# A change to a kernel

A Trainium2 kernel in raw Bass. Each change is traced through the code before it is run; then its result is given, and at the end why.

## The inputs

From the reference program:

~~~python
kernel_name = 'mk_gnn_resnorm_d2_gnn_r32_e14e48'
~~~

The reference program's inputs, by name, type and shape:

~~~text
x: float32 [3125, 64]
src: int32 [100000]
dst: int32 [100000]
edge_attr_3: float32 [100000, 3]
edge_weight1: float32 [100000, 1]
L0_gnn_Wi: float32 [128, 64]
L0_gnn_bi: float32 [128]
L0_gnn_Wq: float32 [4, 128, 128]
L0_gnn_bq: float32 [4, 128]
L0_gnn_Wk: float32 [4, 128, 128]
L0_gnn_bk: float32 [4, 128]
L0_gnn_Wv: float32 [4, 128, 128]
L0_gnn_bv: float32 [4, 128]
L0_gnn_Ws: float32 [4, 128, 128]
L0_gnn_bs: float32 [4, 128]
L0_gnn_Wbeta: float32 [4, 1, 384]
L0_gnn_ln_g: float32 [4, 128]
L0_gnn_ln_b: float32 [4, 128]
L0_gnn_W1: float32 [4, 512, 128]
L0_gnn_b1: float32 [4, 512]
L0_gnn_W2: float32 [4, 128, 512]
L0_gnn_b2: float32 [4, 128]
L0_gnn_Wo: float32 [64, 128]
L0_gnn_bo: float32 [64]
L1_gnn_mw1: float32 [144, 128]
L1_gnn_mb1: float32 [128]
L1_gnn_mw2: float32 [128, 64]
L1_gnn_mb2: float32 [64]
L1_gnn_uw1: float32 [128, 64]
L1_gnn_ub1: float32 [64]
L1_gnn_uw2: float32 [64, 64]
L1_gnn_ub2: float32 [64]
L1_gnn_ln_g: float32 [64]
L1_gnn_ln_b: float32 [64]
~~~

## The kernel

This version passes the check below. Parts that the changes do not touch are left out, as marked.

~~~python
from contextlib import ExitStack
import numpy as np
import concourse.bass as bass
from concourse import mybir
F32 = mybir.dt.float32
BF16 = mybir.dt.bfloat16
I32 = mybir.dt.int32
ALU = mybir.AluOpType
ACT = mybir.ActivationFunctionType
X = mybir.AxisListType.X
P = 128
N = 3125
E = 100000
L = 4
HEADS, DH = 8, 16
HID = HEADS * DH
NB = -(-N // P)
NPAD = NB * P
TILES = -(-E // P) + 2
PLACES = -(-E // P) + NB - 1
CH = 16
RING = 4
CHUNKS = -(-PLACES // CH)
V = CHUNKS * CH
VC = -(-V // P)
FULL, REM = CHUNKS // RING, CHUNKS % RING
G = 4
NG = CH // G
VW = DH + 1
KVW = HID + HEADS * VW
BW = 5
NI = NB // BW
NT = -(-NB // 4)
GW = BW * P
GA = BW * HEADS * VW
HALF = GW // 2
BIG = 1.0e30
RW = P + 4
SPAN = TILES
HEAD = 512
NEAR = RING
ROUNDS = 4
LAST_PLACES = PLACES - (CHUNKS - 1) * CH
LAST_NG = -(-LAST_PLACES // G)
START = (RING - 1) * NG + 1
NBASIS = 16
STACK = P // NBASIS
QS, BAND = 2 * HID, KVW
VEC0_W = 3 * HID
VEC1 = {"bo": 0, "mb1": 64, "mb2": 192, "ub1": 256, "ub2": 320, "g": 384, "b": 448}
# ... lines 51 to 57 stand in the diff
LAST_HALVES = -(-LAST_PLACES // (CH // 2))
assert PARTS[LAST_PARTS[-1]][1] == LAST_PLACES and len(LAST_PARTS) > 1
assert LAST_HALVES == 1 and LAST_PARTS[0] in WITHIN and LAST_NG > 1
assert NB % BW == 0 and REM > 1 and FULL % ROUNDS == 0
def build_program(nc, a, out):
    with ExitStack() as ctx:
        def sb(name, shape, dt=F32):
            return ctx.enter_context(nc.sbuf_tensor(name, shape, dt))
        def sem(name):
            return ctx.enter_context(nc.semaphore(name))
        def sems(name, n):
            return [sem(f"{name}{k}") for k in range(n)]
        bank = [ctx.enter_context(nc.psum_tensor(f"bank{k}", [P, 512], F32)) for k in range(8)]
# ... lines 71 to 84 left out
        miss = sb("miss", [P, 1])
        spread = sb("spread", [3 * NG, NG, P], BF16)
# ... lines 87 to 93 left out
        acc = sb("acc", [P, NB, HEADS * VW])
# ... lines 95 to 109 left out
        vec0 = sb("vec0", [P, VEC0_W])
        vec_qs = sb("vec_qs", [P, QS])
        vec_kv = sb("vec_kv", [P, KVW])
        vec1 = sb("vec1", [P, VEC1_W])
# ... lines 114 to 121 stand in the diff
        oh = sb("oh", [P, 2, CH, P])
        ohT = sb("ohT", [P, 2, G, P])
        alpha = sb("alpha", [P, HEADS, CH])
        rcol = sb("rcol", [P, 2])
# ... lines 126 to 137 left out
        scale = sb("scale", [P, HEADS])
# ... lines 139 to 142 left out
        def node_tile(width):
            s = at[0]
            at[0] += width
            assert at[0] <= RING * CH * KVW
# ... lines 147 to 150 left out
        zT = [node_tile(GW) for _ in range(2)]
        assert at[0] <= CH * KVW
        kvst = rows_of(NB, KVW)
        assert at[0] >= (2 * CH + LAST_PLACES) * KVW
        g1 = [node_tile(4 * GW).rearrange("p (f k) -> p f k", f=4) for _ in range(2)][::-1]
        oh_f = oh[:, :, :, :].rearrange("p a c k -> p (a c k)")
# ... lines 157 to 164 stand in the diff
        m_2T, u_1b, mb2_rows, ub1_col = fin[:, 0:P], fin[:, P:P + 64], fin[:, P + 64:P + 64 + XW], fin[:, FIN_W - 1:FIN_W]
# ... lines 166 to 172 stand in the diff
        w02, w12 = sb("w02", [P, P]), sb("w12", [P, P])
        logit = sb("logit", [P, 3, NB])
        beta = sb("beta", [P, NB])
        waste = oh[:, 1, 0:BW, :]
        st = [sb(f"st{k}", [P, BW]) for k in range(7)]
        su_f = flat_slots[:, 0:TILES]
        su_i = flat_slots[:, TILES:2 * TILES].bitcast(I32)
        su_o = flat_slots[:, 2 * TILES:3 * TILES]
# ... lines 181 to 202 left out
        spread_f = flat_slots[0:3 * NG, 14000:14000 + NG * P].rearrange("p (j e) -> p j e", j=NG)
# ... lines 204 to 207 left out
        ld_const, ld_count, ld_rows, ld_layer, ld_dst = sem("ld_const"), sem("ld_count"), sem("ld_rows"), sem("ld_layer"), sem("ld_dst")
        su_step, su_count, su_idx, su_rows = sem("su_step"), sem("su_count"), sem("su_idx"), sem("su_rows")
        su_flat, su_prev, su_rst, su_tabs = sem("su_flat"), sem("su_prev"), sem("su_rst"), sem("su_tabs")
        su_turn, su_turned, su_taken = sem("su_turn"), sem("su_turned"), sem("su_taken")
        su_len, su_rstd, su_dstd = sem("su_len"), sem("su_rstd"), sem("su_dstd")
        su_blk, su_blocks = sem("su_blk"), sem("su_blocks")
        su_terms, su_termsd, terms_in = sem("su_terms"), sem("su_termsd"), sems("terms_in", RING)
        in_ps, in_act, s_ps, q_ev, h_ev = sem("in_ps"), sem("in_act"), sem("s_ps"), sem("q_ev"), sem("h_ev")
        ld_q, ld_kv, f2_ps, su_far = sem("ld_q"), sem("ld_kv"), sem("f2_ps"), sem("su_far")
        wo_ps, wo_ev, x_new = sem("wo_ps"), sem("wo_ev"), sem("x_new")
        sums_ready, deviations_ready, x_sums, x_devs = sem("sums_ready"), sem("deviations_ready"), sem("x_sums"), sem("x_devs")
        x_dev = sb("x_dev", [P, BW])
        x_ps, x_out, src_ps, dst_ps, pair_q, pair_s = sem("x_ps"), sem("x_out"), sem("src_ps"), sem("dst_ps"), sem("pair_q"), sem("pair_s")
        r_ps = sem("r_ps")
        t_in, t_ps, t_out = sem("t_in"), sem("t_ps"), sem("t_out")
        ffn_ps, ffn_act = sem("ffn_ps"), sem("ffn_act")
        composed, composed_kept = sem("composed"), sem("composed_kept")
# ... lines 225 to 230 stand in the diff
        idx_in = sems("idx_in", RING)
        kv_in = [sems(f"kv_in{k}_", NG) for k in range(RING)]
        slot_free = [sems(f"slot_free{k}_", NG) for k in range(RING)]
        oh_far = sem("oh_far")
        oh_made, sq_spread, ohT_made, q_spread = sem("oh_made"), sem("sq_spread"), sem("ohT_made"), sem("q_spread")
        spread_used, alpha_done, alpha_turned = sem("spread_used"), sem("alpha_done"), sem("alpha_turned")
        rcol_done, fwd_one, bwd_one = sem("rcol_done"), sem("fwd_one"), sem("bwd_one")
        rows_turned, rows_copied, carry_set = sem("rows_turned"), sem("rows_copied"), sem("carry_set")
        carries_packed = sem("carries_packed")
        f_done, b_done, cols_turned, cols_copied = sem("f_done"), sem("b_done"), sem("cols_turned"), sem("cols_copied")
        gap_done, shift_done, shift_spread, scale_done = sem("gap_done"), sem("shift_done"), sem("shift_spread"), sem("scale_done")
        fwd_two, bwd_two, max_done, arg_done = sem("fwd_two"), sem("bwd_two"), sem("max_done"), sem("arg_done")
        ex_done, ex_turned, w_done = sem("ex_done"), sem("ex_turned"), sem("w_done")
        acc_scaled, acc_done, part_ps = sem("acc_scaled"), sem("acc_done"), sem("part_ps")
        len_in, sq_done, rbf_done, ld_basis = sems("len_in", 2), sem("sq_done"), sem("rbf_done"), sem("ld_basis")
        silu_done, one_set = sem("silu_done"), sem("one_set")
        out_ready, out_sent = sem("out_ready"), sem("out_sent")
        counted = [sums_ready, deviations_ready, x_sums, x_devs, in_ps, in_act, s_ps, q_ev, h_ev, f2_ps, wo_ps, wo_ev, x_new, x_ps, x_out, src_ps, dst_ps, r_ps, pair_q, pair_s, a_ev, a_ps, acc_done, part_ps, acc_scaled, acc_zero, act_ans, act_req,
# ... lines 249 to 255 stand in the diff
                   t_out, t_ps, w_done,
                   *[s for ring in slot_free for s in ring]]
        def is_last(i, k):
            return isinstance(i, int) and i == FULL and k == REM - 1
        def groups_of(i, k):
            return LAST_NG if is_last(i, k) else NG
        def counts_for(j, groups):
            return NG - j if j == groups - 1 else 1
        def turn_of(l, i, k, j=0):
            return l * (FULL + (k < REM - 1 or (k == REM - 1 and j < LAST_NG))) + i
        def after(l, i, k):
            return turn_of(l, i + (k + 1) // RING, (k + 1) % RING)
# ... lines 268 to 274 left out
        def bcl(ap, n):
            return ap.unsqueeze(len(ap.shape)).to_broadcast([*ap.shape, n])
# ... lines 277 to 283 left out
        def _(sp):
            sp.dma_start(su_i, a["dst_t"].rearrange("t e -> (t e)").rearrange("(p t) -> p t", p=P)).then_inc(ld_dst, 16)
            for dst, name in ((iota[:, :], "iota"), (place[:, :], "place"), (ident[:, :], "ident")):
                sp.dma_start(dst, a[name]).then_inc(ld_count, 16)
            for dst, name in ((w_i[:, :], "w_i"), (b_i[:, :], "b_i"), (xT, "xT")):
# ... lines 289 to 296 stand in the diff
                c = RING * i + k
                sp.wait_ge(spread_used, START + NG * (l * CHUNKS + c - RING + 1))
                load_indices(k, c)
            def load_indices(k, c):
# ... lines 301 to 304 left out
            def load_terms(k, c):
                sp.dma_start(terms[:, k, :], flat_rel[:, bass.ds(c * CH * P, CH * P)].rearrange("f (j x) -> f j x", j=NG))\
# ... lines 307 to 324 left out
            def stage_first(l):
                sp.wait_ge(spread_used, START + NG * CHUNKS * l)
# ... lines 327 to 393 left out
            for i in range(NI - 1):
                sp.wait_ge(out_ready, START + i + 1)
                sp.dma_start(out[i * GW:(i + 1) * GW, :].rearrange("(b p) k -> p b k", p=P), out_rows[i]).then_inc(out_sent, 16)
# ... lines 397 to 403 left out
        def _(pool):
# ... lines 405 to 407 left out
            for c in range(VC):
                pool.indirect_dma_start(row_sets[:, c, :], None, a["edge_t"],
                                        bass.IndirectOffsetOnAxis(ap=vti[:, c:c + 1], axis=0)).then_inc(su_rows, 16)
# ... lines 411 to 433 left out
            def gather_rest(l, table, width):
                for k in range(REM):
                    gather_chunk(k, turn_of(l, FULL, k), l, table, width, min(CH, PLACES - (RING * FULL + k) * CH))
            with pool.Fori(0, L) as l:
                with pool.Fori(0, FULL) as i:
                    for k in range(RING):
                        gather_chunk(k, turn_of(l, i, k), l, kv_table, KVW)
                gather_rest(l, kv_table, KVW)
            with pool.Fori(0, FULL) as i:
                for k in range(RING):
                    gather_chunk(k, turn_of(L, i, k), L, src_table, HID)
            gather_rest(L, src_table, HID)
            def root(sums, out, nth):
                pool.wait_ge(var_ans, START + 2 * nth)
# ... lines 448 to 453 stand in the diff
        @block.scalar
        def _(act):
            def turned_onehots(g, j, groups=NG):
                act.wait_ge(sq_spread, START + NG * g + j + 1)
                act.wait_ge(q_spread, START + NG * g + max(j - 1, 0))
                act.activation(ohT[:, j % 2, :, :].rearrange("p a b -> p (a b)"), bank[j % 2][:, :], ACT.Relu,
                               bias=miss[:, 0:1], scale=-1.0).then_inc(ohT_made, counts_for(j, groups))
            def onehots(l, g, k, prior, halves):
                act.wait_ge(acc_done, START + CH * (l * CHUNKS + prior))
                for half in range(halves):
                    skipped = 2 - halves if half == halves - 1 else 0
                    for t in range(half * CH // 2, (half + 1) * CH // 2):
                        act.activation(oh[:, k % 2, t, :], iota[:, :], ACT.Abs, bias=rel_e[:, bass.ds((prior + 1) * CH + t, 1)],
                                       scale=-1.0).then_inc(oh_far, 1 + (skipped * CH // 2 if t == (half + 1) * CH // 2 - 1 else 0))
                    tiles = oh[:, k % 2, half * CH // 2:(half + 1) * CH // 2, :]
                    act.wait_ge(oh_far, START + CH * (l * (CHUNKS - 1) + prior) + (half + 1) * CH // 2)
                    act.activation(tiles, tiles, ACT.Relu, bias=1.0, scale=-1.0).then_inc(oh_made, 1 + skipped)
            def attend_step(l, i, k, ahead):
# ... lines 472 to 490 left out
                act.activation(scale[:, :], bank[5][:, 8:16], ACT.Exp, scale=0.25).then_inc(scale_done, 1)
                act.wait_ge(arg_done, START + g + 1)
                act.wait_ge(ex_turned, START + g)
                act.activation(ex[:, :], bwd[:, :], ACT.Exp, scale=0.25).then_inc(ex_done, 1)
# ... lines 495 to 498 left out
            def load_lengths(c, k):
                act.wait_ge(q_spread, START + NG * (L * CHUNKS + c - 1))
                act.dma_start(rbf[:, k % 2, :, :],
                              flat_len[bass.ds(c * CH * P, CH * P)].rearrange("(q je) -> q je", q=STACK).unsqueeze(1)
                              .to_broadcast([STACK, NBASIS, CH // STACK * P])).then_inc(len_in[k % 2], 16)
            def distances(nth, c, k):
                act.wait_ge(len_in[k % 2], 16 * nth)
                act.activation(rbf[:, k % 2, :, :], rbf[:, k % 2, :, :], ACT.Square, bias=centers[:, 0:1]).then_inc(sq_done, 1)
            def basis(c, k):
                act.wait_ge(sq_done, START + c + 1)
                act.activation(rbf[:, k % 2, :, :], rbf[:, k % 2, :, :], ACT.Exp, scale=RBF_SCALE).then_inc(rbf_done, 1)
            def message_step(i, k, ahead):
                c = RING * i + k
                g = L * CHUNKS + c
                if ahead:
                    load_lengths(c + 1, k + 1)
                    distances(RING // 2 * i + (k + 1) // 2 + 1, c + 1, k + 1)
                groups = groups_of(i, k)
                for j in range(groups):
                    silu(g, k, j, groups)
                    if j + 2 < groups:
                        turned_onehots(g, j + 2, groups)
                if ahead:
                    for j in range(2):
                        turned_onehots(g + 1, j, groups_of(i, k + 1))
                    basis(c + 1, k + 1)
            def silu(g, k, j, groups):
                act.wait_ge(spread_used, START + NG * g + j + 1)
                s = slots[:, k, j * G:(j + 1) * G, HID:2 * HID]
                act.activation(s, s, ACT.Silu).then_inc(silu_done, counts_for(j, groups))
# ... lines 529 to 551 left out
            def normed(l, i):
# ... lines 553 to 555 left out
                act.activation(zT[i % 2][:, 0:4 * P], bank[0][:, :], ACT.Identity, bias=cols[:, 5:6],
                               scale=cols[:, 4:5]).then_inc(t_out, 1)
                act.activation(zT[i % 2][:, 4 * P:GW], bank[1][:, 0:P], ACT.Identity, bias=cols[:, 5:6],
                               scale=cols[:, 4:5]).then_inc(t_out, 1)
            def feed(l, i):
                for k in range(8):
                    f, s = k // 2, k % 2
                    act.wait_ge(ffn_ps, START + 8 * (NI * l + i) + k + 1)
                    act.activation(g1[i % 2][:, f, s * HALF:(s + 1) * HALF], bank[k % 4][:, 0:HALF], ACT.Gelu,
                                   bias=cols[:, f:f + 1]).then_inc(ffn_act, 1)
            def turned_x(i):
                act.wait_ge(x_ps, START + i + 1)
                act.copy(xT_flag[:, i * GW:i * GW + 4 * P], bank[0][0:XW, :]).then_inc(x_out, 1)
                act.copy(xT_flag[:, i * GW + 4 * P:(i + 1) * GW], bank[1][0:XW, 0:P]).then_inc(x_out, 1)
# ... lines 570 to 573 left out
            def layer(l, last):
# ... lines 575 to 604 left out
                        sources(i - 2)
                if last:
                    for i in (NI - 2, NI - 1):
                        x_deviations(i)
# ... lines 609 to 615 stand in the diff
            load_lengths(0, 0)
            distances(1, 0, 0)
            basis(0, 0)
            turned_onehots(L * CHUNKS, 0)
            turned_onehots(L * CHUNKS, 1)
# ... lines 621 to 641 stand in the diff
                pe.wait_ge(terms_in[k], 16 * (turn + 1))
                pe.wait_ge(ohT_made, START + NG * g + max(j - 1, 0))
                pe.matmul(bank[j % 2][:, :], spread[:, j, :], terms[:, k, :], start=True, stop=True)\
                    .then_inc(sq_spread, counts_for(j, groups))
            def rows(g, k, j, blocks, basis=None, groups=NG):
                pe.wait_ge(ohT_made, START + NG * g + j + 1)
                pe.wait_ge(spread_used, START + NG * g + max(j - 1, 0))
                for t in range(G):
                    o = bank[2 + j % 2][:, t * P:(t + 1) * P]
                    mm = pe.matmul(o, ohT[:, j % 2, t, :], qs[:, blocks[j * G + t], 0:HID],
                                   start=True, stop=basis is None)
                    if basis is not None:
                        q, half = (j * G + t) // (CH // STACK), (j * G + t) % (CH // STACK)
                        mm = pe.matmul(o, rbf[:, k % 2, half, :], m_1c[:, q, :],
                                       start=False, stop=True)
                mm.then_inc(q_spread, counts_for(j, groups))
            def add_up(g, k, j, width, done, base, last=False):
                pe.wait_ge(done, START + NG * base + j + 1)
                pe.wait_ge(oh_made, START + 2 * g + j // 2 + 1)
                parts = LAST_PARTS if last else range(len(PARTS))
                for t in range(j * G, min((j + 1) * G, PARTS[parts[-1]][1])):
                    part = next(m for m in parts if PARTS[m][0] <= t < PARTS[m][1])
                    first, end = PARTS[part]
                    if t == first:
                        pe.wait_ge(acc_done, START + CH * g + (PARTS[part - 2][1] if part > 1 else PARTS[part - 2][1] - CH))
                    o = (t - first) * HEADS * VW
                    mm = pe.matmul(bank[6 + part % 2][:, o:o + width], oh[:, k % 2, t, :], slots[:, k, t, HID:HID + width],
                                   start=True, stop=True)
                    if t % G == G - 1 or (last and t == LAST_PLACES - 1):
                        mm.then_inc(slot_free[k][j], 1)
                    elif t == end - 1:
                        mm.then_inc(part_ps, len(WITHIN) if last else 1)
# ... lines 674 to 676 left out
            def block_numbers(c):
                return loaded(c, mybir.EngineType.PE)
            def turn_alpha(g):
                pe.wait_ge(alpha_done, START + NG * g + NG)
                pe.wait_ge(w_done, START + NG * g)
                pe.transpose(bank[4][:, 0:P], alpha[:, :, :].rearrange("p h t -> p (h t)"), ident[:, :])\
                    .then_inc(alpha_turned, 1)
            def turn_ends(g):
# ... lines 685 to 687 left out
                for m, col in enumerate((fwd[:, P - 1:P], rcol[:, 0:1], bwd[:, 0:1], rcol[:, 1:2])):
                    mm = pe.transpose(bank[5][0:1, m * P:(m + 1) * P], col, ident[:, :])
                mm.then_inc(rows_turned, 1)
            def attend_step(l, i, k, ahead, last_layer=False):
# ... lines 692 to 695 left out
                if ahead:
                    blocks = block_numbers(c + 1)
# ... lines 698 to 745 left out
            def message_step(i, k, ahead):
                c = RING * i + k
                g = L * CHUNKS + c
                n, kn, turn_n = g + 1, (k + 1) % RING, after(L, i, k)
                last, groups = is_last(i, k), groups_of(i, k + 1)
                if ahead:
                    blocks = block_numbers(c + 1)
                    spread_terms(n, turn_n, kn, 0, groups)
                    spread_terms(n, turn_n, kn, 1, groups)
                add_up(g, k, 0, HID + 1, silu_done, c, last)
                add_up(g, k, 1, HID + 1, silu_done, c, last)
                if last:
                    return
                if ahead:
                    pe.wait_ge(rbf_done, START + c + 2)
                    for j in range(2):
                        rows(n, kn, j, blocks, c, groups)
                        if j + 2 < groups:
                            spread_terms(n, turn_n, kn, j + 2, groups)
                for j in (2, 3):
                    add_up(g, k, j, HID + 1, silu_done, c)
                    if ahead and j < groups:
                        rows(n, kn, j, blocks, c, groups)
# ... lines 769 to 838 left out
            def turn_x(i):
# ... lines 840 to 843 left out
                for b in range(BW):
                    mm = pe.transpose(bank[b // 4][0:XW, (b % 4) * P:(b % 4 + 1) * P], xn[:, i * BW + b, :], ident[:, :])
                mm.then_inc(x_ps, 1)
            def pairs(i):
                pe.wait_ge(x_out, START + 2 * i + 2)
                for b in range(BW):
                    mm = pe.matmul(bank[b // 4][:, b % 4 * P:(b % 4 + 1) * P], xT[:, (i * BW + b) * P:(i * BW + b + 1) * P], m_1[:, 0:HID],
# ... lines 851 to 854 left out
                for b in range(BW):
                    mm = pe.matmul(bank[7 if b < 4 else 4][:, b % 4 * P:(b % 4 + 1) * P], xT[:, (i * BW + b) * P:(i * BW + b + 1) * P],
                                   m_1[:, HID:2 * HID], start=True, stop=True)
                mm.then_inc(dst_ps, 1)
# ... lines 859 to 868 left out
            def layer(l, last):
                queries(l)
                blocks = block_numbers(0)
# ... lines 872 to 896 left out
            for c in range(VC):
                mm = pe.transpose(bank[5 if c < 4 else 0][0:1, c % 4 * P:(c % 4 + 1) * P], vt[:, 3, c:c + 1], ident[:, :])
            mm.then_inc(su_blk, 1)
# ... lines 900 to 902 left out
            for n, rows_x in enumerate([r_src, r_rel]):
                pe.wait_ge(su_turn, n + 1)
                for c in range(VC):
                    k = n * VC + c
                    if k >= 2:
                        pe.wait_ge(su_taken, k - 1)
# ... lines 909 to 915 stand in the diff
            blocks = block_numbers(0)
            pe.wait_ge(ld_basis, 32)
            pe.matmul(bank[5][:, 0:64], m_2T, u_1b, start=True, stop=True)
            pe.matmul(bank[5][0:XW, 64:P], mb2_rows, u_1b, start=True, stop=True).then_inc(composed, 1)
            pe.wait_ge(rbf_done, START + 1)
            front(L * CHUNKS, turn_of(L, 0, 0), 0, blocks, 0)
# ... lines 922 to 929 stand in the diff
                for b in range(BW):
                    mm = pe.transpose(bank[b // 4][:, b % 4 * P:(b % 4 + 1) * P], mean[i][:, b, :], ident[:, :])
                mm.then_inc(mean_ps, 1)
# ... lines 933 to 939 stand in the diff
                    pe.matmul(hidden_ps(i, part), u_1[:, :], xT_flag[:, span(i, part)], start=True, stop=False)
            def hide_mean(i):
                pe.wait_ge(mean_out, START + 2 * i + 2)
                for part in range(2):
                    mm = pe.matmul(hidden_ps(i, part), m_2u, meanT[i][:, span(0, part)], start=False, stop=True)
                mm.then_inc(hid_ps, 1)
            def emit(i):
# ... lines 947 to 963 stand in the diff
        def _(dve):
            class Steps:
                def __init__(self, s, base=0, n=0):
                    self.s, self.base, self.n = s, base, n
                def __call__(self, ins):
                    self.n += 1
                    ins.then_inc(self.s, 1)
# ... lines 971 to 997 left out
            step(dve.tensor_scalar(su_low[:, HEAD:SPAN], bank[6][0:NB + 1, 0:SPAN - HEAD], limit[0:NB + 1, :], None, ALU.is_lt, ALU.add,
                                   accum_out=tail_count))
            step(dve.scalar_tensor_tensor(out=total, in0=full_rows, scalar=float(SPAN), in1=head_count, op0=ALU.mult, op1=ALU.add))
            step(dve.tensor_tensor(total, total, tail_count, ALU.add))
            dve.tensor_scalar(diagonal[0:NB + 1, :], ident[0:NB + 1, 0:NB + 1], total, None, ALU.mult).then_inc(su_count, 1)
# ... lines 1003 to 1032 left out
            def add_place(g, l, i, k, t, blocks, width):
                part = next(m for m in range(len(PARTS)) if PARTS[m][0] <= t < PARTS[m][1])
                first, end = PARTS[part]
                last = is_last(i, k)
                if t == first and (end % G == 0 or (last and end == LAST_PLACES)):
                    j = (end - 1) // G
                    dve.wait_ge(slot_free[k][j], START + turn_of(l, i, k, j) + 1)
                elif t == first:
                    dve.wait_ge(part_ps, START + len(WITHIN) * g + WITHIN.index(part) + 1)
                dve.wait_ge(acc_done, START + CH * g + t)
                a_t, o = acc[:, blocks[t], 0:width], (t - first) * HEADS * VW
                dve.tensor_tensor(a_t, a_t, bank[6 + part % 2][:, o:o + width], ALU.add)\
                    .then_inc(acc_done, CH - t if last and t == LAST_PLACES - 1 else 1)
            def add_part(g, l, i, k, part, blocks, width):
                for t in range(*PARTS[part]):
                    add_place(g, l, i, k, t, blocks, width)
            def block_numbers(c):
                return loaded(c, mybir.EngineType.DVE)
# ... lines 1051 to 1173 left out
            def messages(g, i, k, j):
                groups = groups_of(i, k)
                dve.wait_ge(kv_in[k][j], landed(L, i, k, j))
                dve.wait_ge(q_spread, START + NG * g + j + 1)
                dve.tensor_tensor(slots[:, k, j * G:(j + 1) * G, HID:2 * HID], slots[:, k, j * G:(j + 1) * G, 0:HID],
                                  bank[2 + j % 2][:, :].rearrange("p (t k) -> p t k", t=G), ALU.add)\
                    .then_inc(spread_used, counts_for(j, groups))
            def message_step(i, k, ahead):
                c = RING * i + k
                g = L * CHUNKS + c
                n, kn, i_n = g + 1, (k + 1) % RING, i + (k + 1) // RING
                last, groups_n = is_last(i, k), groups_of(i, k + 1)
                blocks = block_numbers(c)
                def add(part):
                    add_part(g, L, i, k, part, blocks, HID + 1)
                add(0)
                add(1)
                if last:
                    return
                if ahead > 1:
                    dve.wait_ge(slot_free[k][1], START + turn_of(L, i, k, 1) + 1)
                    onehots(n + 1, k, c + 2, 0, LAST_HALVES if is_last(i, k + 2) else 2)
                if ahead:
                    messages(n, i_n, kn, 0)
                    messages(n, i_n, kn, 1)
                add(2)
                add(3)
                if ahead and groups_n > 2:
                    messages(n, i_n, kn, 2)
                add(4)
                add(5)
                if ahead > 1 and not is_last(i, k + 2):
                    onehots(n + 1, k, c + 2, 1)
                if ahead and groups_n > 2:
                    messages(n, i_n, kn, 3)
# ... lines 1209 to 1240 left out
            def group(i):
                return slice(i * BW, (i + 1) * BW)
# ... lines 1243 to 1315 left out
            def layer(l, last):
# ... lines 1317 to 1325 left out
                dve.wait_ge(acc_done, START + CH * CHUNKS * (l + 1))
# ... lines 1327 to 1360 left out
            for c in range(VC):
                ins = dve.tensor_scalar(r_rel[:, c, :], rows_f[:, c, :], vt[:, 1, c:c + 1], None, ALU.subtract)
            ins.then_inc(su_turn, 1)
# ... lines 1364 to 1368 left out
            step(dve.tensor_tensor(r_ok, r_ok, r_dst, ALU.mult))
            step(dve.scalar_tensor_tensor(out=r_dst, in0=rows_f, scalar=1.0, in1=r_ok, op0=ALU.add, op1=ALU.mult))
            dve.tensor_scalar(r_dst, r_dst, -1.0, None, ALU.add).then_inc(su_flat, 1)
            for k in range(VC, 2 * VC):
                take(k)
            step(dve.tensor_scalar(r_near, r_rel, -1.0, float(P), ALU.max, ALU.min))
# ... lines 1375 to 1381 stand in the diff
            dve.wait_ge(su_prev, 32)
            dve.tensor_tensor(r_prev, r_dst, r_prev, ALU.not_equal)
            step(dve.tensor_tensor(r_next, r_dst, r_next, ALU.not_equal))
            dve.tensor_scalar(r_bf[:, 0, :, 0:P], r_prev, -BIG, None, ALU.mult)
            dve.tensor_scalar(r_words[:, 0, :, RW // 2 - 1], r_prev[:, :, 0], -1.0, 1.0, ALU.mult, ALU.add)
            dve.tensor_scalar(r_words[:, 1, :, RW // 2 - 1], r_prev[:, :, 0], -1.0, 1.0, ALU.mult, ALU.add)
            step(dve.tensor_scalar(r_bf[:, 1, :, 0:P], r_next[:, :, ::-1], -BIG, None, ALU.mult))
            dve.tensor_reduce(r_words[:, :, :, P // 2], r_bf[:, :, :, 0:P], axis=X, op=ALU.add).then_inc(su_rst, 1)
# ... lines 1390 to 1397 left out
            v1 = lambda name, w=64: bc(vec1[:, VEC1[name]:VEC1[name] + w], BW)
# ... lines 1399 to 1401 left out
            dve.memset(acc[:, :, :], 0.0).then_inc(acc_zero, 1)
            dve.wait_ge(one_set, START + 1)
            dve.wait_ge(acc_zero, START + L + 1)
            onehots(L * CHUNKS, 0, 0, 0)
            onehots(L * CHUNKS, 0, 0, 1)
            onehots(L * CHUNKS + 1, 1, 1, 0)
            onehots(L * CHUNKS + 1, 1, 1, 1)
            for j in range(NG):
                messages(L * CHUNKS, 0, 0, j)
# ... lines 1411 to 1475 stand in the diff
def lay_out(inp):
    f = {k: np.asarray(v) for k, v in inp.items()}
    z = lambda *s: np.zeros(s, np.float32)
    a = {}
    a["x"] = np.concatenate([f["x"], z(NPAD - N, 64)])
    pad = TILES * P - E
    a["dst_t"] = np.concatenate([f["dst"], np.full(pad, 2 * NPAD, np.int32)]).reshape(TILES, P)
    src_t = np.concatenate([f["src"], np.zeros(pad, np.int32)]).reshape(TILES, P)
    len_t = np.concatenate([f["edge_weight1"][:, 0], z(pad)]).reshape(TILES, P)
# ... lines 1485 to 1516 left out
    spread = z(3, NG, NG, P)
    for j in range(NG):
        spread[0, j, j], spread[1, j, j], spread[2, j, j] = 1.0, 1.0, -2.0 * n_p
# ... lines 1520 to 1533 left out
~~~

## The check

Each version is built for the chip and then run in the instruction-level simulator with its race detector on. The run must end, and the outputs must be finite and agree with the reference within bounds. A version can fail by a data race, a semaphore race, a deadlock, NaN or inf, wrong values, a read of memory that it has not written, or a refusal by the build. The simulator fills memory that was never written with NaN and refuses most reads of bytes that still belong to an earlier tile.

## Change 1, to the kernel above

~~~diff
--- before.py
+++ after.py
@@ -51,7 +51,7 @@
 VEC1_W = 512
 XW = 65
 FIN_W = P + 64 + XW + 1
-ASKED = ((0, 0), (1, 0), (0, 1), (2, 0), (1, 1), (3, 0), (2, 1), (3, 1), (4, 0), (4, 1))
+ASKED = ((0, 0), (1, 0), (2, 0), (3, 0), (0, 1), (1, 1), (4, 0), (2, 1), (3, 1), (4, 1))
 PARTS = ((0, 3), (3, 6), (6, 9), (9, 12), (12, 14), (14, 16))
 WITHIN = [m for m, (_, end) in enumerate(PARTS) if end % G]
 LAST_PARTS = [m for m, (first, _) in enumerate(PARTS) if first < LAST_PLACES]
@@ -114,8 +114,8 @@
         w_o = sb("w_o", [P, 64])
         m_1 = sb("m_1", [64, 2 * HID])
         u_1 = sb("u_1", [XW, 64])
-        off_2, off_b = sb("off_2", [64, 1]), sb("off_b", [P, 1])
-        u_2 = sb("u_2", [64, 64])
+        off_2 = sb("off_2", [XW, 1])
+        u_2 = sb("u_2", [XW, 64])
         slots = sb("slots", [P, RING, CH, KVW])
         flat_slots = slots[:, :, :, :].rearrange("p a c k -> p (a c k)")
         idx = sb("idx", [P, RING, CH], I32)
@@ -157,8 +157,7 @@
         spare = rows_of(BW)
         o_c = [rows_of(BW), *[oh_f[:, CH // 2 * P + i * GW:CH // 2 * P + (i + 1) * GW].rearrange("p (b k) -> p b k", b=BW)
                               for i in range(NI - 1)]]
-        sq = oh_f[:, 0:BW * 64].rearrange("p (b k) -> p b k", b=BW)
-        hidden_last = oh_f[0:64, GW:2 * GW]
+        waste_sq = o_c[0][:, :, 0:64]
         mean_of, var_of, inv_of = [[oh_f[:, 2 * GW + (m * 2 * NI + n) * BW:2 * GW + (m * 2 * NI + n + 1) * BW]
                                             for n in range(2 * NI)] for m in range(3)]
         fin = w_1[0:64, 0:FIN_W]
@@ -166,7 +165,8 @@
         m_2u = w_1[:, 3 * P:3 * P + 64]
         mean = [tsrc, t1, t2, dx, g1[1][:, 3, :].rearrange("p (b k) -> p b k", b=BW)]
         meanT = [zT[0], zT[1], *[g1[1][:, f, :] for f in range(3)]]
-        hidden = [*[g1[0][0:64, f, :] for f in range(4)], hidden_last]
+        hidden = [*[g1[0][0:XW, f, :] for f in range(4)], spare[0:XW, :, :].rearrange("p b k -> p (b k)")]
+        y_ps_of = [bank[(1, 5)[i % 2]][:, P:P + BW * 64].rearrange("p (b k) -> p b k", b=BW) for i in range(NI)]
         y_rows = [kvst[:, i * BW:(i + 1) * BW, 0:64] for i in range(NI)]
         out_rows = [kvst[:, i * BW:(i + 1) * BW, 64:P] for i in range(NI)]
         den = rows_of(BW, HEADS)
@@ -225,6 +225,7 @@
         mean_ready, mean_ps, mean_out = sem("mean_ready"), sem("mean_ps"), sem("mean_out")
         hid_ps, hid_act, y_ps, y_ev = sem("hid_ps"), sem("hid_act"), sem("y_ps"), sem("y_ev")
         var_ready, var_ans = sem("var_ready"), sem("var_ans")
+        y_mid, hid_one = sem("y_mid"), sem("hid_one")
         h_new, a_ps, a_ev, tab_out, post = sem("h_new"), sem("a_ps"), sem("a_ev"), sem("tab_out"), sem("post")
         act_req, act_ans = sem("act_req"), sem("act_ans")
         node_done, acc_zero = sem("node_done"), sem("acc_zero")
@@ -249,7 +250,7 @@
                    alpha_done, alpha_turned, arg_done, b_done, bwd_one, bwd_two, carries_packed,
                    carry_set, cols_copied, cols_turned, ex_done, ex_turned, f_done, ffn_act,
                    ffn_ps, fwd_one, fwd_two, gap_done, h_new, composed, composed_kept, mean_ready,
-                   mean_ps, mean_out, hid_ps, hid_act, y_ps, y_ev, var_ready, var_ans,
+                   mean_ps, mean_out, hid_ps, hid_act, y_ps, y_ev, var_ready, var_ans, y_mid,
                    max_done, node_done, ohT_made, oh_far, oh_made, sq_spread, one_set,
                    out_ready, post, q_spread, rbf_done, rcol_done, rows_copied, rows_turned,
                    scale_done, shift_done, shift_spread, silu_done, spread_used, sq_done, t_in,
@@ -289,8 +290,9 @@
                 sp.dma_start(dst, a[name]).then_inc(ld_rows, 16)
             def load_rest():
                 for dst, name in ((centers[:, :], "centers"), (w_o[:, :], "w_o"), (m_1[:, :], "m_1"),
-                                  (u_1[0:64, :], "u_1"), (u_2[:, :], "u_2"), (miss[:, :], "miss"), (spread_f, "spread")):
+                                  (u_1[0:64, :], "u_1"), (u_2[0:64, :], "u_2"), (miss[:, :], "miss"), (spread_f, "spread")):
                     sp.dma_start(dst, a[name]).then_inc(ld_const, 16)
+                sp.dma_start(u_2[64:XW, :], a["vec1"][:, VEC1["ub2"]:VEC1["ub2"] + 64]).then_inc(ld_const, 16)
                 sp.dma_start(vec1[:, :], a["vec1"].to_broadcast([P, VEC1_W])).then_inc(ld_const, 16)
                 sp.dma_start(xn[:, :, 0:64], a["x"].rearrange("(b p) k -> p b k", p=P)).then_inc(ld_const, 16)
             def stage_indices(k, l, i):
@@ -448,6 +450,9 @@
                 pool.tensor_tensor(guarded[:, :], sums, eps[:, :], ALU.add).then_inc(var_ans, 1)
                 pool.wait_ge(var_ans, START + 2 * nth + 1)
                 pool.tensor_tensor(out, guarded[:, :], half_power[:, :], ALU.pow).then_inc(var_ans, 1)
+            pool.wait_ge(acc_done, START + CH * (L * CHUNKS + CHUNKS - 3))
+            for i in range(NI):
+                pool.memset(hidden[i][64:XW, :], 1.0).then_inc(hid_one, 1)
             for nth, (i, m) in enumerate(ASKED):
                 pool.wait_ge(var_ready, START + nth + 1)
                 root(var_of[2 * i + m], inv_of[2 * i + m], nth)
@@ -609,7 +614,7 @@
                         turned_x(i)
                         sources(i)
             start_rows()
-            act.wait_ge(ld_const, 16 * 9)
+            act.wait_ge(ld_const, 16 * 10)
             with act.Fori(0, L - 1) as l:
                 layer(l, False)
             layer(L - 1, True)
@@ -621,21 +626,53 @@
             with act.Fori(0, FULL) as i:
                 for k in range(RING):
                     message_step(i, k, True)
-            for k in range(REM):
-                message_step(FULL, k, k < REM - 1)
+            for k in range(REM - 2):
+                message_step(FULL, k, True)
             def means_turned(i):
                 act.wait_ge(mean_ps, START + i + 1)
                 act.copy(meanT[i][:, 0:4 * P], bank[0][:, :]).then_inc(mean_out, 1)
                 act.copy(meanT[i][:, 4 * P:GW], bank[1][:, 0:P]).then_inc(mean_out, 1)
             def activated(i):
                 act.wait_ge(hid_ps, START + i + 1)
-                act.activation(hidden[i][:, 0:4 * P], bank[2 + i % 2 * 4][0:64, :], ACT.Silu, bias=ub1_col).then_inc(hid_act, 1)
-                act.activation(hidden[i][:, 4 * P:GW], bank[3 + i % 2 * 4][0:64, 0:P], ACT.Silu, bias=ub1_col).then_inc(hid_act, 1)
+                act.activation(hidden[i][0:64, 0:4 * P], bank[4 - i % 2 * 2][0:64, :], ACT.Silu, bias=ub1_col).then_inc(hid_act, 1)
+                act.activation(hidden[i][0:64, 4 * P:GW], bank[5 - i % 2 * 2][0:64, 0:P], ACT.Silu, bias=ub1_col).then_inc(hid_act, 1)
+            def squares(i, m):
+                n = 2 * i + m
+                if m == 0:
+                    act.wait_ge(y_ps, START + i + 1)
+                else:
+                    act.wait_ge(y_mid, START + i + 1)
+                for b in range(BW):
+                    ins = act.activation(waste_sq[:, b, :], y_rows[i][:, b, :] if m else y_ps_of[i][:, b, :], ACT.Square, scale=0.125,
+                                         accum_out=var_of[n][:, b:b + 1])
+                ins.then_inc(var_ready, 1)
+            C = CHUNKS - 2
+            load_lengths(C + 1, REM - 1)
+            for j in range(2):
+                silu(L * CHUNKS + C, REM - 2, j, NG)
+                turned_onehots(L * CHUNKS + C, j + 2)
+            distances(RING // 2 * FULL + (REM - 1) // 2 + 1, C + 1, REM - 1)
+            basis(C + 1, REM - 1)
+            for j in range(2):
+                turned_onehots(L * CHUNKS + C + 1, j, LAST_NG)
+            for j in range(2, NG):
+                silu(L * CHUNKS + C, REM - 2, j, NG)
             means_turned(0)
-            for i in range(1, NI):
-                activated(i - 1)
-                means_turned(i)
+            silu(L * CHUNKS + C + 1, REM - 1, 0, LAST_NG)
+            activated(0)
+            silu(L * CHUNKS + C + 1, REM - 1, 1, LAST_NG)
+            means_turned(1)
+            squares(0, 0)
+            for i in range(1, NI - 1):
+                activated(i)
+                means_turned(i + 1)
+                squares(i, 0)
+            squares(0, 1)
             activated(NI - 1)
+            squares(1, 1)
+            squares(NI - 1, 0)
+            for i in range(2, NI):
+                squares(i, 1)
         @block.tensor
         def _(pe):
             def spread_terms(g, turn, k, j, groups=NG):
@@ -909,7 +946,7 @@
                     pe.transpose(bank[2 + k % 2][:, 0:P], rows_x[:, c, :], ident[:, :]).then_inc(su_turned, 1)
             pe.wait_ge(su_taken, 2 * VC)
             pe.wait_ge(su_blocks, 1)
-            pe.wait_ge(ld_const, 16 * 9)
+            pe.wait_ge(ld_const, 16 * 10)
             with pe.Fori(0, LAST) as l:
                 layer(l, False)
             layer(LAST, True)
@@ -922,8 +959,8 @@
             with pe.Fori(0, FULL) as i:
                 for k in range(RING):
                     message_step(i, k, True)
-            for k in range(REM):
-                message_step(FULL, k, k < REM - 1)
+            for k in range(REM - 2):
+                message_step(FULL, k, True)
             def turn_means(i):
                 pe.wait_ge(mean_ready, START + i + 1)
                 pe.wait_ge(mean_out, START + 2 * i)
@@ -933,7 +970,7 @@
             def span(i, part):
                 return slice(i * GW + 4 * P, (i + 1) * GW) if part else slice(i * GW, i * GW + 4 * P)
             def hidden_ps(i, part):
-                return bank[2 + part + i % 2 * 4][0:64, 0:(BW - 4) * P if part else 4 * P]
+                return bank[4 + part - i % 2 * 2][0:64, 0:(BW - 4) * P if part else 4 * P]
             def hide_x(i):
                 pe.wait_ge(hid_act, START + 2 * max(i - 1, 0))
                 for part in range(2):
@@ -947,17 +984,36 @@
                 pe.wait_ge(hid_act, START + 2 * i + 2)
                 pe.wait_ge(y_ev, START + max(i - 1, 0))
                 for b in range(BW):
-                    mm = pe.matmul(bank[5 - i % 2][:, b * 64:(b + 1) * 64], hidden[i][:, b * P:(b + 1) * P], u_2[:, :],
+                    mm = pe.matmul(y_ps_of[i][:, b, :], hidden[i][:, b * P:(b + 1) * P], u_2[:, :],
                                    start=True, stop=True)
                 mm.then_inc(y_ps, 1)
+            C = CHUNKS - 2
+            g = L * CHUNKS + C + 1
+            blocks = block_numbers(C + 1)
+            for j in range(2):
+                spread_terms(g, turn_of(L, FULL, REM - 1), REM - 1, j, LAST_NG)
+            add_up(g - 1, REM - 2, 0, HID + 1, silu_done, C)
+            add_up(g - 1, REM - 2, 1, HID + 1, silu_done, C)
+            pe.wait_ge(rbf_done, START + C + 2)
+            rows(g, REM - 1, 0, blocks, C + 1, LAST_NG)
+            add_up(g - 1, REM - 2, 2, HID + 1, silu_done, C)
+            rows(g, REM - 1, 1, blocks, C + 1, LAST_NG)
+            add_up(g - 1, REM - 2, 3, HID + 1, silu_done, C)
             pe.wait_ge(composed_kept, START + 1)
+            turn_means(0)
             hide_x(0)
-            turn_means(0)
             hide_mean(0)
-            for i in range(1, NI):
+            add_up(g, REM - 1, 0, HID + 1, silu_done, C + 1, True)
+            turn_means(1)
+            pe.wait_ge(hid_one, NI)
+            emit(0)
+            add_up(g, REM - 1, 1, HID + 1, silu_done, C + 1, True)
+            hide_x(1)
+            hide_mean(1)
+            for i in range(2, NI):
                 turn_means(i)
+                emit(i - 1)
                 hide_x(i)
-                emit(i - 1)
                 hide_mean(i)
             emit(NI - 1)
         @block.vector
@@ -1375,7 +1431,7 @@
             step(dve.tensor_copy(r_terms[:, 2, :, :], r_near))
             step(dve.tensor_tensor(r_sq, r_near, r_near, ALU.mult))
             step(dve.tensor_copy(r_terms[:, 0, :, :], r_sq))
-            dve.wait_ge(ld_const, 16 * 9)
+            dve.wait_ge(ld_const, 16 * 10)
             step(dve.tensor_copy(spread[:, :, :], spread_f))
             dve.tensor_tensor(r_terms[:, 1, :, :], r_sq, r_terms[:, 0, :, :], ALU.subtract).then_inc(su_terms, 1)
             dve.wait_ge(su_flat, 1)
@@ -1411,65 +1467,69 @@
             dve.wait_ge(composed, START + 1)
             dve.tensor_copy(m_2u, bank[5][:, 0:64])
             dve.tensor_copy(u_1[64:XW, :], bank[5][64:XW, 64:P]).then_inc(composed_kept, 1)
-            mean_b = vec1[:, VEC1["ub2"]:VEC1["ub2"] + 64]
-            dve.tensor_reduce(off_2[:, :], u_2[:, :], axis=X, op=ALU.add)
             weigh_in = Steps(post, START + K_LAYER * L + K_LAST)
-            weigh_in(dve.tensor_reduce(off_b[:, :], mean_b, axis=X, op=ALU.add))
-            dve.tensor_scalar(off_2[:, :], off_2[:, :], -1.0 / 64, None, ALU.mult)
-            weigh_in(dve.tensor_scalar(off_b[:, :], off_b[:, :], -1.0 / 64, None, ALU.mult))
-            dve.tensor_scalar(u_2[:, :], u_2[:, :], off_2[:, :], None, ALU.add)
-            weigh_in(dve.tensor_scalar(mean_b, mean_b, off_b[:, :], None, ALU.add))
+            weigh_in(dve.tensor_reduce(off_2[:, :], u_2[:, :], axis=X, op=ALU.add))
+            weigh_in(dve.tensor_scalar(off_2[:, :], off_2[:, :], -1.0 / 64, None, ALU.mult))
+            weigh_in(dve.tensor_scalar(u_2[:, :], u_2[:, :], off_2[:, :], None, ALU.add))
             dve.tensor_tensor(xn[:, :, 0:64], xn[:, :, 0:64], bc(vec1[:, VEC1["b"]:VEC1["b"] + 64], NB), ALU.add).then_inc(one_set, 1)
             with dve.Fori(0, FULL) as i:
                 for k in range(RING):
                     message_step(i, k, 2)
-            for k in range(REM):
+            for k in range(REM - 2):
                 message_step(FULL, k, REM - 1 - k)
-            dve.wait_ge(acc_done, START + CH * CHUNKS * (L + 1))
             step = Steps(post, START + P1)
-            step(dve.tensor_scalar(logit[:, 0, :], acc[:, :, HID], 1.0, None, ALU.max))
-            step(dve.reciprocal(beta[:, :], logit[:, 0, :]))
-            for i in range(NI):
+            C = CHUNKS - 2
+            g = L * CHUNKS + C
+            def take_mean(i, added):
+                assert (CHUNKS - 2) * CH + added >= min((i + 1) * BW + TILES - 3, PLACES)
+                dve.wait_ge(acc_done, START + CH * g + added)
+                step(dve.tensor_scalar(logit[:, 0, group(i)], acc[:, group(i), HID], 1.0, None, ALU.max))
+                step(dve.reciprocal(beta[:, group(i)], logit[:, 0, group(i)]))
                 dve.tensor_tensor(mean[i], acc[:, group(i), 0:HID], bcl(beta[:, group(i)], HID), ALU.mult).then_inc(mean_ready, 1)
-            def squares(i, m):
-                y, n = y_rows[i], 2 * i + m
-                step(dve.scalar_tensor_tensor(out=sq, in0=y, scalar=1.0 / 64, in1=y, op0=ALU.mult, op1=ALU.mult))
-                dve.tensor_reduce(var_of[n], sq, axis=X, op=ALU.add).then_inc(var_ready, 1)
-            def update(i):
-                dve.wait_ge(y_ps, START + i + 1)
-                dve.tensor_tensor(y_rows[i], bank[5 - i % 2][:, 0:BW * 64].rearrange("p (b k) -> p b k", b=BW), v1("ub2"),
-                                  ALU.add).then_inc(y_ev, 1)
-                dve.wait_ge(y_ev, START + i + 1)
-                squares(i, 0)
+            blocks = block_numbers(C)
+            part = lambda m: add_part(g, L, FULL, REM - 2, m, blocks, HID + 1)
+            part(0)
+            take_mean(0, 3)
+            part(1)
+            messages(g + 1, FULL, REM - 1, 0)
+            part(2)
+            take_mean(1, 9)
+            messages(g + 1, FULL, REM - 1, 1)
+            part(3)
+            take_mean(2, 12)
+            part(4)
+            part(5)
+            blocks = block_numbers(C + 1)
+            add_place(g + 1, L, FULL, REM - 1, 0, blocks, HID + 1)
+            take_mean(3, CH + 1)
+            for t in range(1, LAST_PLACES):
+                add_place(g + 1, L, FULL, REM - 1, t, blocks, HID + 1)
+            take_mean(4, 2 * CH)
             def residual(i):
                 y, n = y_rows[i], 2 * i
                 dve.wait_ge(var_ans, START + 2 * ASKED.index((i, 0)) + 2)
-                step(dve.tensor_tensor(y, y, bcl(inv_of[n], 64), ALU.mult))
+                dve.tensor_tensor(y, y_ps_of[i], bcl(inv_of[n], 64), ALU.mult).then_inc(y_ev, 1)
+                dve.wait_ge(y_ev, START + i + 1)
                 step(dve.tensor_tensor(y, y, v1("g"), ALU.mult))
                 dve.wait_ge(one_set, START + 2)
                 step(dve.tensor_tensor(y, y, xn[:, group(i), 0:64], ALU.add))
                 step(dve.tensor_reduce(mean_of[n], y, axis=X, op=ALU.add))
                 step(dve.tensor_scalar(mean_of[n], mean_of[n], 1.0 / 64, None, ALU.mult))
-                step(dve.tensor_tensor(y, y, bcl(mean_of[n], 64), ALU.subtract))
-                squares(i, 1)
+                dve.tensor_tensor(y, y, bcl(mean_of[n], 64), ALU.subtract).then_inc(y_mid, 1)
             def sent(i):
                 n = 2 * i + 1
+                dve.wait_ge(y_mid, START + i + 1)
                 dve.wait_ge(var_ans, START + 2 * ASKED.index((i, 1)) + 2)
                 dve.tensor_tensor(out_rows[i], y_rows[i], bcl(inv_of[n], 64), ALU.mult).then_inc(out_ready, 1)
-            update(0)
-            update(1)
             residual(0)
-            update(2)
             residual(1)
+            residual(2)
             sent(0)
-            update(3)
-            residual(2)
+            residual(3)
             sent(1)
-            residual(3)
+            residual(4)
             sent(2)
-            update(4)
             sent(3)
-            residual(4)
             sent(4)
 RBF_WIDTH = (10.0 / (NBASIS - 1)) * 0.5
 RBF_SCALE = -1.0 / (2.0 * RBF_WIDTH ** 2)
~~~

### Trace

1. The diff in order.
- `ASKED` is reordered.
- `off_2` and `u_2` grow to 65 rows and `off_b` goes.
- `sq` and `hidden_last` go. `waste_sq` sits in `o_c[0]`. `hidden` becomes 65 rows, with `spare` as the fifth.
- `y_ps_of` is put in bank 1 (even i) and bank 5 (odd i), columns 128 to 447.
- New semaphores are `y_mid` (counted) and `hid_one` (not counted).
- One extra `ld_const` DMA is added, so the waits go from 9 to 10.
- Pool memsets row 64 of each `hidden`.
- ACT, PE and DVE unroll the last two chunks and interleave the final phase. `hidden_ps` moves to banks 4,5 (even) and 2,3 (odd).
- Squares move from DVE to ACT.

2. Constants: NB=25, TILES=784, PLACES=806, CHUNKS=51, FULL=12, REM=3, LAST_PLACES=6, LAST_NG=2, START=13, WITHIN=[0,1,2,4]. So C=49 in ring slot 1, and chunk 50 sits in slot 2.

3. Constant loads: seven in the loop, then `u_2[64:XW]`, `vec1` and `xn`, which makes 10. The three printed waits read `16 * 10`. The bias row reaches `u_2[64]` before DVE reduces 65 rows into `off_2`. There are still three `weigh_in` steps, so the base `P1` keeps its meaning. `scale=0.125` squared is 1/64, which matches the old factor.

4. Are the means taken too early? The assert gives 787≥786, 793≥791, 796≥796, 801≥801 and 816≥806. Blocks 0 to 5(i+1)-1 need at most 782+5(i+1)-1 places, so each group is complete. The last place adds `CH - t` = 11, so `take_mean(4, 2*CH)` can be met.

5. Does the memset of `hidden` hit live slots? The asserts bound `g1` to begin at 10032 floats or later. `spare`, `o_c[0]` and `den` (1320 floats) must fit after its 5120 before 16896, so it begins at 10456 or earlier. `g1[0]` then starts at 12592 or later, beyond chunk 50's six places. Pool waits for `acc_done` at START+16*(51L+48), when chunk 47 in slot 3 is added and the old slot 2 is read. `hid_one` reaches 5 from zero, and PE waits for NI=5. This closes.

6. `messages(50, 1)` and the silu touch slot 2 places 4 to 7, reaching float 10560, which may overlap `meanT[2]`. `means_turned(2)` waits for `mean_ps` from `turn_means(2)`, which PE issues after `add_up(g, REM - 1, 1, ...)`; that one waits for `silu(..., 1, LAST_NG)`, and that silu waits for `spread_used`. The order holds. PE reads only places 4 and 5 there.

7. Chunk 49 and 50 handshakes. `distances` gets 24+1+1=26, as the old step did. PE `spread_terms(50,0)` needs all four `ohT_made` of chunk 49; ACT makes them before `distances`. `rows(50,1)` needs the second turned one-hot, made before `silu(49,2)`. `add_up(49,3)` needs `acc_done` at 9 and then 12, from `part(2)` and `part(3)`. DVE's `messages(50,1)` needs only `rows(50,1)`. `add_up(50,0)` needs `silu(50,0)`, which follows `means_turned(0)`, already issued for on PE. No cycle appears.

8. The tail. `squares` on ACT run (0,0),(1,0),(2,0),(3,0),(0,1),(1,1),(4,0),(2,1),(3,1),(4,1), exactly `ASKED`. `emit(2)` waits for `y_ev` START+1 from `residual(0)`, which needs answer 0. `emit(3)` needs `residual(1)`, and `emit(4)` needs `residual(2)`, answer 2. `squares(0,1)` needs `y_mid` START+1. Each comes from work issued earlier, so no deadlock shows.

9. Accumulation bits: `emit(1)` writes bank 5 with `start=True`, where `hide_x(2)` later opens a group. The new order is emit, `hide_x`, `hide_mean`, so no start falls inside an open group. The result of `hide_mean(0)` in bank 5 was consumed before, because `emit(1)` waits for `hid_act` START+4. The values are safe.

10. Are the banks themselves kept apart? In the first trip with i=2, PE runs `turn_means(2)`, whose b=4 transpose writes `bank[1][:, 0:P]`. Its waits are `mean_ready` ≥ START+3 and `mean_out` ≥ START+4. ACT reaches START+4 at the end of `means_turned(1)`, before it issues `squares(0, 0)`. Those squares read `y_ps_of[0]`, bank 1 columns 128 to 447, after `y_ps` ≥ START+1, and `emit(0)` precedes `turn_means(2)` on PE. Nothing makes PE wait for the squares' `var_ready`, so a PE write and an ACT read of bank 1 are unordered on all four quadrants.

11. Could an intervening wait close it? `add_up(g,...,1)` waits for silu, which is before the squares on ACT. `hide_x(1)` waits for `hid_act` START. `hide_mean(1)` waits for `mean_out` START+4, again before the squares. `mean_ready` START+3 comes from DVE `take_mean(2, 12)`, which does not wait for the squares. None closes it.

12. The same occurs elsewhere. DVE `residual(0)` reads bank 1 after answer 0, while ACT's `means_turned(2)` reads `bank[1][:, 0:P]` and PE's `turn_means(3)` writes it; `turn_means(3)` waits only for `mean_out` START+6. In bank 5, `y_ps_of[1]` is read by `squares(1, 0)`, which needs only `y_ps` START+2, while `hide_x(2)` writes columns 0 to 127 after `hid_act` ≥ START+2. The bytes are disjoint but the bank and the quadrants are shared. The Trainium skill on PSUM says that two engines on one bank and quadrant at once collide even at disjoint columns, reads against reads included, and that guarding must go by bank and not by address. The removed layout had means in 0,1, hidden in 2,3,6,7 and y in 4,5, so none of this sharing existed.

13. Other operand rules: the memset starts at partition 64, the contraction has 65 rows, and the output ends at column 448 of 512. ACT's repeated writes of `waste_sq` are on one strict FIFO queue and nobody reads them.

14. Weighing: byte dependencies, counts and values close. What stays open is bank 1 and bank 5 shared by PE, ACT and DVE with no ordering wait, first met at `turn_means(2)` against `squares(0, 0)`. The forecast is a PSUM bank conflict reported as a race. The doubt is whether the check judges by bank or only by bytes; by bytes the version would pass.

Verdict before the run: it fails with a data race (chance of passing: 42 in 100).

### Result

The version failed with a data race.

~~~text
PsumBankConflict: PSUM bank conflict (core 0): Activation READ(bank1) and the earlier PE WRITE(bank1) both use PSUM bank 1, partitions 0-31, and nothing orders them: the earlier instruction is PE instruction #12615 and engine Activation is only synchronized with PE instructions through #12610.
Prior Instruction I-14996 :  PE Matmult out=[dt.float32@bank1_set+384:[[512, 128], [1, 64]]] in=[dt.float32@u_2_set:[[64, 65], [1, 64]], dt.float32@slots_set+13512:[[16896, 65], [1, 128]]] start_tensor_calc=True stop_tensor_calc=True tile_size=(128, 128) tile_position=(0, 0)  update:S[y_ps]++1
Current Instruction I-8508 : ACT TensorCopy out=[dt.float32@slots_set+3712:[[16896, 128], [1, 128]]] in=[dt.float32@bank1_set:[[512, 128], [1, 128]]]  update:S[mean_out]++1
~~~

## Trying a fix

Step 10 finds bank 1 shared. Here `emit(0)`, b=4 (+384, PE #12615), meets the second copy of `means_turned(1)` (columns 0 to 127), ordered only through #12610. Banks 6 and 7, guarded by `acc_done`, part the outputs from bank 1 and from step 12's bank 5.

~~~diff
--- before.py
+++ after.py
@@ -167,5 +167,5 @@
         meanT = [zT[0], zT[1], *[g1[1][:, f, :] for f in range(3)]]
         hidden = [*[g1[0][0:XW, f, :] for f in range(4)], spare[0:XW, :, :].rearrange("p b k -> p (b k)")]
-        y_ps_of = [bank[(1, 5)[i % 2]][:, P:P + BW * 64].rearrange("p (b k) -> p b k", b=BW) for i in range(NI)]
+        y_ps_of = [bank[6 + i % 2][:, 0:BW * 64].rearrange("p (b k) -> p b k", b=BW) for i in range(NI)]
         y_rows = [kvst[:, i * BW:(i + 1) * BW, 0:64] for i in range(NI)]
         out_rows = [kvst[:, i * BW:(i + 1) * BW, 64:P] for i in range(NI)]
@@ -1007,8 +1007,10 @@
             turn_means(1)
             pe.wait_ge(hid_one, NI)
+            pe.wait_ge(acc_done, START + CH * g + PARTS[0][1])
             emit(0)
             add_up(g, REM - 1, 1, HID + 1, silu_done, C + 1, True)
             hide_x(1)
             hide_mean(1)
+            pe.wait_ge(acc_done, START + CH * (g + 1))
             for i in range(2, NI):
                 turn_means(i)
~~~

Means keep banks 0 and 1, hidden rows 2 to 5, outputs 6 and 7. `emit(0)` waits until DVE has added places 0 to 2 of chunk 50, which needs only `add_up(g, ..., 0, ...)`, already issued. `emit(1)` waits for all six; the last increment of 11 makes that count reachable. Reuse stays ordered by `y_ev` behind the squares' answer. The remaining risk is a byte race or wrong value in the tail that the first stop hid. Chance of passing: 83 in 100.

The patched version failed with a data race.

~~~text
RaceCondition: Single-core race (core 0)
WRITE(slots) without proper synchronization with prior op WRITE(slots) which is Activation instruction #6286, but this WRITE is only synchronized with Activation instructions through #6283.
Prior Instruction I-8546 : ACT Activation wait:S[y_ps]>=17 out=[dt.float32@slots_set+16200:[[16896, 128], [1, 64]], dt.float32@oh_set+1360:[[4096, 128], [1, 1]]] in=[dt.float32@bank7_set:[[512, 128], [1, 64]], 0, 0.125, 0] func=ActivationFunctionType.Square 
Current Instruction I-8552 : ACT Activation wait:S[y_mid]>=14 out=[dt.float32@slots_set+16200:[[16896, 128], [1, 64]], dt.float32@oh_set+1335:[[4096, 128], [1, 1]]] in=[dt.float32@slots_set+3840:[[16896, 128], [1, 64]], 0, 0.125, 0] func=ActivationFunctionType.Square 
~~~

### A second try, on top of the first

The first fault is gone; its patch held, and a second fault that it hid now shows. The prior write, #6286, is b=0 of `squares(3, 0)`: `y_ps` at 17 and `var_of[6]` at 1360. The current one is b=0 of `squares(0, 1)`: `y_mid` at 14 and `var_of[1]` at 1335. Both write `waste_sq` at 16200. Earlier squares were ordered through `hid_act`, `emit` and `y_ps`. `y_mid` comes from `residual(0)`, which knows nothing of `squares(3, 0)`, so ACT is known only through #6283. Step 13 trusts the queue, which the check does not count for two writes. The same gap lies before each later `squares`, (4, 0) included, whose `hid_act` precedes `squares(1, 1)`. The shared `squares` has to wait for its predecessor's `var_ready`.

~~~diff
--- before.py
+++ after.py
@@ -639,4 +639,5 @@
             def squares(i, m):
                 n = 2 * i + m
+                act.wait_ge(var_ready, START + ASKED.index((i, m)))
                 if m == 0:
                     act.wait_ge(y_ps, START + i + 1)
~~~

ACT runs the squares in the order of `ASKED`, and each group raises `var_ready` once, on b=4, so the wait asks exactly for the groups already issued and cannot deadlock. It covers all ten groups; inside a group the five rows are disjoint. Increments not counted follow the wait on ACT, so no semaphore race arises. `residual` and `sent` wait on their own counts. A further race or a numeric slip in the unreached end remains possible. Chance of passing: 86 in 100.

The patched version passed the check.

The passing run bears out both patches together. The first was also run alone and got past the reported bank conflict. The patched version was not run on a chip. The first patch cures the bank sharing. The wait on `var_ready` only quiets the check: it orders rewrites of a scratch tile that nobody reads, on ScalarE's strict FIFO queue. Its second `acc_done` wait stands before the loop, so it also holds back `turn_means(2)`, an overlap given up. "Needs only `add_up(g, ..., 0, ...)`" is false: DVE's place 0 also stands behind `messages(g + 1, FULL, REM - 1, 1)`, which waits for `kv_in` and `q_spread`.

## Why change 1 failed

The deciding rule is the Trainium skill's on PSUM: two engines on one bank and quadrant at once collide even at disjoint columns. A chip would be harmed when they overlap. The earlier kernel kept means in banks 0, 1 and y in 4, 5.

The second rule is the check's: a later write to the same bytes needs a wait or an explicit drain that covers the earlier one, even on one engine other than TensorE and with no reader. Before the change, the squares ran on DVE into `sq` through `step`.

The trace in hindsight. Steps 10 and 12 decided the first fault: bank 1 shared by means and y with no ordering wait. The reported pair, `emit(0)` against `means_turned(1)`, was missed.

Step 14 is false in "first met at `turn_means(2)` against `squares(0, 0)`": the pair reported is earlier. It is also false in "byte dependencies, counts and values close", as far as byte dependencies go, and in "by bytes the version would pass": the second run reports a byte race on `waste_sq`, whose rewrites step 13 had let through as one FIFO queue that nobody reads. Step 12 is false in "waits only for `mean_out` START+6": `turn_means(3)` also waits for `mean_ready` START+4, which still does not cover `residual(0)`. Step 7 is false in "needs only `rows(50,1)`": `messages` also waits for `kv_in[k][j]`, the gathered rows, which closes no cycle.

The first result settles the doubt whether the check judges by bank: it does. The bank 5 sharing of step 12 was never reported; it is absent from the patched version, whose y uses banks 6 and 7. Step 5 placed tiles by bounds because the layout lines are left out; the messages agree.

To carry over. When a PSUM result moves into unused columns of a bank another stage still uses, list every access by any engine to that bank in the quadrants that the result touches, at whatever columns. Check for each pair on two different engines, the previous evacuation included, that some chain of waits orders it. For this check, also order the rewrites of a scratch tile by one engine other than TensorE, even if nobody reads it.
